# Masked cross-attention and ternary-weight quantized feed-forward block over 32 tiles

A Trainium2 kernel in raw Bass, and a series of changes to it. Each change is traced through the code, then its result is given.

The kernel runs 32 tiles through a five-stage software pipeline in which each step works on tiles p, f, m, n and o, one tile apart. Six steps are peeled, a `Fori` of six turns issues four steps each, and six more steps drain the pipeline. The weights are loaded ahead of the steps, then divided by their mean absolute value, rounded and clamped at the start of steps 1 and 3 through `weights1` and `weights2`. SP moves data, PE multiplies and transposes into PSUM, Act evaluates tanh, Gelu, square and absolute sums and some scalings and copies, and Pool and Vector do the remaining arithmetic. Most dependences inside the steps are carried by a semaphore whose threshold `done`, `before`, `landed` or `landed_before` computes from the tile number, and many buffers are rings of two or four slots.

## The inputs

The reference program's inputs, by name, type and shape:

~~~text
x: float32 [32, 128, 512]
ctx_2048: float32 [32, 128, 512]
mask_BxS2_bk0: bool [32, 128]
L0_ffn_w1: float32 [2048, 512]
L0_ffn_b1: float32 [2048]
L0_ffn_ln_g: float32 [2048]
L0_ffn_ln_b: float32 [2048]
L0_ffn_w2: float32 [512, 2048]
L0_ffn_b2: float32 [512]
~~~

## The kernel

This version passes the check below.

~~~python
from contextlib import ExitStack
import numpy as np
import concourse.bass as bass
from concourse import mybir
ALU = mybir.AluOpType
ACT = mybir.ActivationFunctionType
F32 = mybir.dt.float32
BF16 = mybir.dt.bfloat16
F16 = mybir.dt.float16
U8 = mybir.dt.uint8
AX_X = mybir.AxisListType.X
P = 128
UNROLL = 4
STAGES = 5
PEELED = 6
EPS = 1e-5
CLIP = 1e-5
QMAX = 127.0
MASKED = 1e30
FLOOR = 1e28
HALF_OFFSET = 1536.0
ROUND = 1.5 * 2.0 ** 23
MAGIC = ROUND + float(0x6600)
PARTS = 6
class Tile:
    def __init__(self, turn, place):
        self.turn, self.place, self.fixed = turn, place, isinstance(turn, int)
    def number(self):
        return self.turn * UNROLL + self.place
    def slot(self, ring):
        return self.place % ring
    def done(self, n=1, m=None):
        return self.turn * (UNROLL * n) + (self.place * n + (n if m is None else m))
    def before(self, back, n=1):
        return self.turn * (UNROLL * n) + (self.place + 1 - back) * n
    def has(self, back):
        if self.fixed:
            return self.number() >= back
        assert self.place >= back
        return True
    def landed(self, ring):
        return self.turn * (16 * UNROLL // ring) + 16 * (self.place // ring + 1)
    def landed_before(self, ring):
        return self.turn * (16 * UNROLL // ring) + 16 * (self.place // ring)
def build(nc, x_in, ctx_in, ctxT_in, mask_in, w1T_in, b1_in, g_in, b_in, w2T_in, b2_in, pick_in, out):
    NT, _, D = x_in.shape
    FF = w1T_in.shape[1]
    DC = D // P
    FC = FF // P
    HALF = FF // 2
    CH = 512
    SCALE = float(D) ** -0.5
    WN = D * FF
    WCOLS = WN // P
    WCH = 2048
    NWC = WCOLS // WCH
    assert NT % UNROLL == 0 and NT >= 2 * UNROLL and D == CH and FF == 4 * CH
    with ExitStack() as stack:
        def sb(name, shape, dt=F32):
            return stack.enter_context(nc.sbuf_tensor(name, shape, dt))
        def sem(name):
            return stack.enter_context(nc.semaphore(name))
        w1q = sb("w1q", [P, DC, FF], BF16)
        w2q = sb("w2q", [P, FC, D], BF16)
        w2raw = sb("w2raw", [P, WCOLS])
        gain = sb("gain", [P, FF])
        b2bc = sb("b2bc", [P, D])
        b1rows = sb("b1rows", [PARTS, FF], BF16)
        gbrows = sb("gbrows", [2 * PARTS, FF], BF16)
        pick = sb("pick", [2 * PARTS, 3])
        rawb = sb("rawb", [PARTS, FF])
        rawg = sb("rawg", [2 * PARTS, FF])
        ident = sb("ident", [P, P])
        ident_b = sb("ident_b", [P, P], BF16)
        ident_h = sb("ident_h", [P, P], F16)
        ones = sb("ones", [P, P])
        ones_b = sb("ones_b", [1, P], BF16)
        c_magic = sb("c_magic", [P, 1])
        c_less = sb("c_less", [P, 1])
        c_round = sb("c_round", [P, 1])
        c_neghalf = sb("c_neghalf", [P, 1])
        c_half = sb("c_half", [P, 1])
        wsum = sb("wsum", [P, 2, NWC])
        wtot = sb("wtot", [P, 2])
        wmean = sb("wmean", [P, 2])
        wscale = sb("wscale", [P, 2])
        w_half = sb("w_half", [P, 1])
        w_back = sb("w_back", [P, 1])
        w_out = sb("w_out", [P, 1])
        x = sb("x", [P, 4, D])
        ctx = sb("ctx", [P, 2, D])
        ctxT = sb("ctxT", [P, 2, DC, P])
        mask = sb("mask", [1, 2, P], U8)
        maskb = sb("maskb", [1, 2, P], BF16)
        xn = sb("xn", [P, 2, D])
        xnT = sb("xnT", [P, D])
        th = sb("th", [P, P])
        den = sb("den", [P, P])
        rden = sb("rden", [P, P])
        prob = sb("prob", [P, P])
        probT = sb("probT", [P, P])
        x1 = sb("x1", [P, 2, D])
        xc = sb("xc", [P, 2, D])
        x1b = sb("x1b", [P, 4, D])
        q1T = sb("q1T", [P, D], BF16)
        work = sb("work", [P, 4, FF])
        w1raw = work[:, :, :].rearrange("p a f -> p (a f)")
        hid = work[:, 0:2, :]
        yb = work[:, 2:4, :]
        q2T = sb("q2T", [P, FF], BF16)
        junk = sb("junk", [P, FF], BF16)
        outb = sb("outb", [P, 2, D])
        st1 = sb("st1", [P, 6])
        mv1 = sb("mv1", [P, 2])
        pv1 = sb("pv1", [P, 1])
        nm1 = sb("nm1", [P, 1])
        rs1 = sb("rs1", [P, 1])
        nmax = sb("nmax", [P, 1])
        nbias = sb("nbias", [P, 1])
        psum_p = sb("psum_p", [P, 1])
        psafe = sb("psafe", [P, 1])
        rsum = sb("rsum", [P, 1])
        st2 = sb("st2", [P, 6])
        mv2 = sb("mv2", [P, 2])
        nm2 = sb("nm2", [P, 1])
        pv2 = sb("pv2", [P, 1])
        rho = sb("rho", [P, 1])
        am1 = sb("am1", [P, 1])
        c1 = sb("c1", [P, 1])
        rc1 = sb("rc1", [P, 1])
        kq1 = sb("kq1", [P, 1])
        hinv = sb("hinv", [P, 2])
        back = sb("back", [P, 1])
        back_r = sb("back_r", [P, 1])
        bcols = sb("bcols", [P, PARTS], BF16)
        brows = sb("brows", [PARTS, P], BF16)
        gsum = sb("gsum", [P, 2])
        mstd = sb("mstd", [P, 2, 1])
        mstd_r = sb("mstd_r", [P, 2, 1])
        gcols = sb("gcols", [P, 2, PARTS], BF16)
        grows = sb("grows", [2 * PARTS, P], BF16)
        vsum = sb("vsum", [P, 1])
        ve = sb("ve", [P, 1])
        eve = sb("eve", [P, 2])
        ysum = sb("ysum", [P, 1])
        pk = sb("pk", [P, 1])
        kap = sb("kap", [P, 1])
        am2 = sb("am2", [P, 1])
        c2 = sb("c2", [P, 1])
        rc2 = sb("rc2", [P, 1])
        kq2 = sb("kq2", [P, 1])
        inv2 = sb("inv2", [P, 2])
        r0 = stack.enter_context(nc.psum_tensor("r0", [P, HALF], F32))
        r1 = stack.enter_context(nc.psum_tensor("r1", [P, HALF], F32))
        r2 = stack.enter_context(nc.psum_tensor("r2", [P, HALF], F32))
        ba = stack.enter_context(nc.psum_tensor("ba", [P, CH], F32))
        bb = stack.enter_context(nc.psum_tensor("bb", [P, CH], F32))
        z_ps = [r1, r0]
        c_ps = [r2, r1]
        t_ps = r2[:, :].bitcast(F16)
        acc = r0[:, 0:CH]
        xnT_ps = ba[:, :]
        probT_ps = ba[:, 0:P]
        q1T_ps = ba[:, 0:D // 2].bitcast(F16)
        brows_ps = ba[0:PARTS, 384:384 + P // 2].bitcast(BF16)
        score_ps = bb[:, 0:P]
        read_ps = bb[:, :]
        grows_ps = bb[0:2 * PARTS, 384:384 + P // 2].bitcast(BF16)
        tot_ps = ba[:, 0:2]
        s_w1 = sem("w1_landed"); s_w2 = sem("w2_landed"); s_gain = sem("gain_landed")
        s_b2 = sem("b2_landed"); s_rows = sem("rows_landed")
        s_const = sem("constants_set"); s_ident = sem("identities_set")
        s_wsum1 = sem("w1_sums"); s_wsum2 = sem("w2_sums")
        s_wtot = sem("weight_totals"); s_wall = sem("weight_sums_all"); s_wsc = sem("weight_scales")
        s_wmean = sem("weight_means"); s_wfac = sem("weight_factors")
        s_wr1 = sem("w1_rounded"); s_wc1 = sem("w1_clamped"); s_w1q = sem("w1_ready")
        s_wr2 = sem("w2_rounded"); s_wc2 = sem("w2_clamped"); s_w2q = sem("w2_ready")
        s_split = sem("row_split_steps")
        s_past = sem("waits_past")
        s_x = [sem(f"x_landed{i}") for i in range(4)]
        s_ctx = [sem(f"ctx_landed{i}") for i in range(2)]
        s_ctxT = [sem(f"ctxT_landed{i}") for i in range(2)]
        s_mask = [sem(f"mask_landed{i}") for i in range(2)]
        s_out = [sem(f"out_stored{i}") for i in range(2)]
        s_st1 = sem("x_stats"); s_mv1 = sem("x_mean_var"); s_pv1 = sem("x_var_eps")
        s_rs1 = sem("x_rstd"); s_xn = sem("xn_ready"); s_maskb = sem("mask_bias_ready")
        s_xnTp = sem("xn_transposed"); s_xnT = sem("xnT_ready"); s_score = sem("scores_ready")
        s_nmax = sem("row_max"); s_nb = sem("softmax_bias"); s_th = sem("softmax_tanh")
        s_den = sem("softmax_den"); s_rden = sem("softmax_rden"); s_prob = sem("probs_ready")
        s_psafe = sem("prob_sum_safe"); s_rsum = sem("prob_sum_inverse")
        s_pTp = sem("probs_transposed"); s_pT = sem("probT_ready"); s_read = sem("readout_ready")
        s_x1 = sem("x1_ready"); s_st2 = sem("x1_stats"); s_mv2 = sem("x1_mean_var")
        s_pv2 = sem("x1_var_eps"); s_rho = sem("rho_ready"); s_xc = sem("x1_centred")
        s_x1b = sem("x1_plus_b2"); s_am1 = sem("x1_absmax"); s_c1 = sem("q1_clip")
        s_rc1 = sem("q1_inverse"); s_kq1 = sem("q1_scale"); s_back = sem("b1_factor"); s_hinv = sem("z_scale")
        s_bsp = sem("b1_factor_parts"); s_q1 = sem("q1_ready")
        s_q1Tp = sem("q1_transposed"); s_q1T = sem("q1T_ready"); s_brow = sem("b1_rows_ready")
        s_z = sem("z_ready"); s_tz = sem("z_tanh"); s_silu = sem("silu_ready")
        s_gelu = sem("gelu_ready"); s_gm = sem("gelu_mean"); s_gv = sem("gelu_var_sum")
        s_gg = sem("gelu_gain"); s_ve = sem("gelu_var_eps"); s_std = sem("gelu_std")
        s_gsp = sem("norm_factor_parts"); s_eve = sem("gelu_eps_var_eps")
        s_growp = sem("norm_rows_transposed"); s_grow = sem("norm_rows_ready")
        s_c = sem("norm_offsets_ready"); s_y = sem("y_ready"); s_am2 = sem("y_absmax")
        s_ysq = sem("y_square_sum"); s_pk = sem("y_power"); s_kap = sem("kappa_ready")
        s_c2 = sem("q2_clip"); s_rc2 = sem("q2_inverse"); s_kq2 = sem("q2_scale"); s_q2 = sem("q2_ready")
        s_inv2 = sem("out_scale")
        s_q2Tp = sem("q2_transposed"); s_q2T = sem("q2T_ready"); s_acc = sem("acc_ready")
        s_o = sem("out_ready")
        SPLIT_STEPS = 16
        block = stack.enter_context(nc.Block())
        def settled(eng):
            eng.sem_inc(s_past, 1)
        def steps(eng, step, weights1=None, weights2=None):
            def tiles(turn, place):
                return [Tile(turn, place - k) for k in range(STAGES)]
            def peeled(s):
                return [t if 0 <= t.place < NT else None for t in tiles(0, s)]
            for s in range(PEELED):
                if s == 1 and weights1 is not None:
                    weights1()
                if s == 3 and weights2 is not None:
                    weights2()
                step(*peeled(s))
            turns = (NT - PEELED) // UNROLL
            with eng.Fori(0, turns) as turn:
                for u in range(UNROLL):
                    step(*tiles(turn, PEELED + u))
            for s in range(PEELED + turns * UNROLL, NT + STAGES - 1):
                step(*peeled(s))
        @block.sync
        def _(sp):
            def load_x(t):
                if t.has(4):
                    sp.wait_ge(s_x1, t.before(4))
                settled(sp)
                sp.dma_start(x[:, t.slot(4), :], x_in[t.number(), :, :]).then_inc(s_x[t.slot(4)], 16)
            def load_ctx(t):
                if t.has(2):
                    sp.wait_ge(s_score, t.before(2))
                settled(sp)
                sp.dma_start(ctxT[:, t.slot(2), :, :], ctxT_in[t.number(), :, :, :]).then_inc(s_ctxT[t.slot(2)], 16)
                if t.has(2):
                    sp.wait_ge(s_maskb, t.before(2))
                settled(sp)
                sp.dma_start(mask[:, t.slot(2), :], mask_in[t.number(), :, :]).then_inc(s_mask[t.slot(2)], 16)
                if t.has(2):
                    sp.wait_ge(s_read, t.before(2))
                settled(sp)
                sp.dma_start(ctx[:, t.slot(2), :], ctx_in[t.number(), :, :]).then_inc(s_ctx[t.slot(2)], 16)
            load_x(Tile(0, 0))
            load_x(Tile(0, 1))
            load_ctx(Tile(0, 0))
            sp.dma_start(work[:, :, :], w1T_in.rearrange("(c p) f -> p c f", p=P)).then_inc(s_w1, 16)
            for dst, src in ((rawb[:, :], b1_in.to_broadcast((PARTS, FF))), (rawg[0:PARTS, :], g_in.to_broadcast((PARTS, FF))),
                             (rawg[PARTS:2 * PARTS, :], b_in.to_broadcast((PARTS, FF))), (pick[:, :], pick_in)):
                sp.dma_start(dst, src).then_inc(s_rows, 16)
            sp.dma_start(b2bc[:, :], b2_in.to_broadcast((P, D))).then_inc(s_b2, 16)
            sp.dma_start(gain[:, :], g_in.to_broadcast((P, FF))).then_inc(s_gain, 16)
            sp.dma_start(w2raw[:, :].rearrange("p (c d) -> p c d", c=FC),
                         w2T_in.rearrange("(c p) d -> p c d", p=P)).then_inc(s_w2, 16)
            def store(t):
                sp.wait_ge(s_o, t.done())
                settled(sp)
                sp.dma_start(out[t.number(), :, :], outb[:, t.slot(2), :]).then_inc(s_out[t.slot(2)], 16)
            def step(p, f, m, n, o):
                if p is not None:
                    if not (p.fixed and p.place == 0):
                        load_ctx(p)
                    if not (p.fixed and p.place + 2 >= NT):
                        load_x(Tile(p.turn, p.place + 2))
                if o is not None:
                    store(o)
            steps(sp, step)
            for i in range(2):
                sp.wait_ge(s_out[i], 16 * (NT // 2))
        @block.tensor
        def _(pe):
            def weight_total(k):
                pe.wait_ge(s_const, 1)
                pe.wait_ge(s_wtot, k + 1)
                if k:
                    pe.wait_ge(s_pT, 2)
                pe.matmul(tot_ps[:, k:k + 1], ones[:, :], wtot[:, k:k + 1], start=True, stop=True).then_inc(s_wall, 1)
            def step(p, f, m, n, o):
                if f is not None:
                    if f.fixed and f.place == 0:
                        pe.wait_ge(s_ident, 3)
                    pe.wait_ge(s_xn, f.done())
                    pe.wait_ge(s_pT, f.before(1))
                    if f.fixed and f.place in (0, 2):
                        pe.wait_ge(s_wsc, f.place // 2 + 1)
                    for c in range(DC):
                        mm = pe.transpose(xnT_ps[:, c * P:(c + 1) * P], xn[:, f.slot(2), c * P:(c + 1) * P], ident[:, :])
                    mm.then_inc(s_xnTp, 1)
                if o is not None:
                    pe.wait_ge(s_q2, o.done(2))
                    pe.wait_ge(s_y, o.done(2, 1))
                    q2 = yb[:, o.slot(2), :].bitcast(F16).rearrange("p (n h) -> p n h", h=2)
                    for c in range(FC):
                        mm = pe.transpose(t_ps[:, c * P:(c + 1) * P], q2[:, c * P:(c + 1) * P, 0], ident_h[:, :])
                        if c == FC // 2 - 1 or c == FC - 1:
                            mm.then_inc(s_q2Tp, 1)
                if n is not None:
                    pe.wait_ge(s_gsp, n.done(4))
                    pe.wait_ge(s_x1, n.done() if n.fixed and n.place + 1 == NT else n.done() + 1)
                    pe.transpose(grows_ps, gcols[:, :, :].rearrange("p a b -> p (a b)"), ident_b[:, :]).then_inc(s_growp, 1)
                def second(o, c0, c1):
                    for c in range(c0, c1):
                        mm = pe.matmul(acc, q2T[:, c * P:(c + 1) * P], w2q[:, c, :], start=(c == 0), stop=(c == FC - 1))
                    return mm
                if o is not None:
                    pe.wait_ge(s_q2T, o.done(2, 1))
                    if o.fixed and o.place == 0:
                        pe.wait_ge(s_w2q, NWC)
                    pe.wait_ge(s_silu, SILU_BEFORE(o))
                    second(o, 0, FC // 2)
                if n is not None:
                    pe.wait_ge(s_grow, n.done())
                    for h in range(2):
                        if h == 0:
                            if n.has(1):
                                pe.wait_ge(s_q2T, n.before(1, 2))
                        else:
                            pe.wait_ge(s_silu, SILU_FIRST(n))
                        for c in range(2):
                            f0 = h * HALF + c * CH
                            mm = pe.matmul(c_ps[h][:, c * CH:(c + 1) * CH], grows[:, :], gbrows[:, f0:f0 + CH],
                                           start=True, stop=True)
                        mm.then_inc(s_c, 1)
                if f is not None:
                    pe.wait_ge(s_ctxT[f.slot(2)], f.landed(2))
                    pe.wait_ge(s_maskb, f.done())
                    pe.wait_ge(s_xnT, f.done())
                    pe.wait_ge(s_x1, f.before(1))
                    if n is not None:
                        pe.wait_ge(s_grow, n.done())
                    pe.matmul(score_ps, ones_b[:, :], maskb[:, f.slot(2), :], start=True, stop=False)
                    for c in range(DC):
                        mm = pe.matmul(score_ps, xnT[:, c * P:(c + 1) * P], ctxT[:, f.slot(2), c, :],
                                       start=False, stop=(c == DC - 1))
                    mm.then_inc(s_score, 1)
                if o is not None:
                    pe.wait_ge(s_q2T, o.done(2))
                    second(o, FC // 2, FC).then_inc(s_acc, 1)
                if m is not None:
                    pe.wait_ge(s_q1, m.done())
                    pe.wait_ge(s_bsp, m.done(4))
                    if f is not None:
                        pe.wait_ge(s_xnT, f.done())
                    else:
                        pe.wait_ge(s_pT, m.done())
                    q1 = xc[:, m.slot(2), :].bitcast(F16).rearrange("p (n h) -> p n h", h=2)
                    for c in range(DC):
                        pe.transpose(q1T_ps[:, c * P:(c + 1) * P], q1[:, c * P:(c + 1) * P, 0], ident_h[:, :])
                    pe.transpose(brows_ps, bcols[:, :], ident_b[:, :]).then_inc(s_q1Tp, 1)
                def first(m, h):
                    for c in range(2):
                        f0 = h * HALF + c * CH
                        pe.matmul(z_ps[h][:, c * CH:(c + 1) * CH], brows[:, :], b1rows[:, f0:f0 + CH],
                                  start=True, stop=False)
                    for k in range(DC):
                        for c in range(2):
                            f0 = h * HALF + c * CH
                            mm = pe.matmul(z_ps[h][:, c * CH:(c + 1) * CH], q1T[:, k * P:(k + 1) * P],
                                           w1q[:, k, f0:f0 + CH], start=False, stop=(k == DC - 1))
                    mm.then_inc(s_z, 1)
                if m is not None:
                    if m.fixed and m.place == 0:
                        pe.wait_ge(s_w1q, NWC)
                        pe.wait_ge(s_split, SPLIT_STEPS)
                    pe.wait_ge(s_q1T, m.done())
                    pe.wait_ge(s_brow, m.done())
                    if n is not None:
                        pe.wait_ge(s_y, n.done(2))
                    first(m, 0)
                if f is not None:
                    pe.wait_ge(s_prob, f.done())
                    if m is not None:
                        pe.wait_ge(s_brow, m.done())
                        pe.wait_ge(s_q1T, m.done())
                    pe.transpose(probT_ps, prob[:, :], ident[:, :]).then_inc(s_pTp, 1)
                if m is not None:
                    if o is not None:
                        pe.wait_ge(s_o, o.done())
                    else:
                        pe.wait_ge(s_silu, m.before(1, 2))
                    first(m, 1)
                if f is not None:
                    pe.wait_ge(s_ctx[f.slot(2)], f.landed(2))
                    pe.wait_ge(s_pT, f.done())
                    pe.wait_ge(s_nmax, f.done())
                    pe.wait_ge(s_th, f.done())
                    pe.matmul(read_ps, probT[:, :], ctx[:, f.slot(2), :], start=True, stop=True).then_inc(s_read, 1)
            def SILU_BEFORE(o):
                return min(o.done(2) + 2, 2 * NT) if o.fixed else o.done(2) + 2
            def SILU_FIRST(n):
                return n.done(2, 1)
            steps(pe, step, lambda: weight_total(0), lambda: weight_total(1))
        @block.scalar
        def _(act):
            def to_bf16(raw, dst, clamped, ready):
                flat = dst[:, :, :].rearrange("p a b -> p (a b)")
                for c in range(NWC):
                    act.wait_ge(clamped, c + 1)
                    act.activation(flat[:, c * WCH:(c + 1) * WCH], raw[:, c * WCH:(c + 1) * WCH], ACT.Identity,
                                   bias=c_round[:, 0:1]).then_inc(ready, 1)
            def weights1():
                to_bf16(w1raw, w1q, s_wc1, s_w1q)
            def weights2():
                act.wait_ge(s_w2, 16)
                act.wait_ge(s_gv, 1)
                for c in range(NWC):
                    act.wait_ge(s_wsum2, c)
                    act.activation(junk[:, :], w2raw[:, c * WCH:(c + 1) * WCH], ACT.Abs,
                                   accum_out=wsum[:, 1, c:c + 1]).then_inc(s_wsum2, 1)
                to_bf16(w2raw, w2q, s_wc2, s_w2q)
            act.wait_ge(s_const, 1)
            def step(p, f, m, n, o):
                if f is not None:
                    act.wait_ge(s_xnTp, f.done())
                    act.wait_ge(s_score, f.before(1))
                    act.activation(xnT[:, :], xnT_ps, ACT.Copy).then_inc(s_xnT, 1)
                if n is not None:
                    act.wait_ge(s_growp, n.done())
                    act.wait_ge(s_c, n.before(1, 2))
                    act.activation(grows[:, :], grows_ps, ACT.Copy).then_inc(s_grow, 1)
                if f is not None:
                    act.wait_ge(s_score, f.done())
                    act.wait_ge(s_nb, f.done())
                    act.wait_ge(s_prob, f.before(1))
                    act.activation(th[:, :], score_ps, ACT.Tanh, bias=nbias[:, 0:1], scale=SCALE / 2).then_inc(s_th, 1)
                if n is not None:
                    act.wait_ge(s_y, n.done(2))
                    act.wait_ge(s_pk, n.before(1))
                    if n.fixed and n.place == 0:
                        act.wait_ge(s_wsum2, NWC)
                    act.activation(junk[:, :], yb[:, n.slot(2), :], ACT.Square, accum_out=ysum[:, 0:1]).then_inc(s_ysq, 1)
                if m is not None:
                    act.wait_ge(s_q1Tp, m.done())
                    act.wait_ge(s_z, m.before(1, 2))
                    act.activation(q1T[:, :], q1T_ps, ACT.Identity, bias=c_less[:, 0:1]).then_inc(s_q1T, 1)
                    act.activation(brows[:, :], brows_ps, ACT.Copy).then_inc(s_brow, 1)
                def tanh_z(m, h):
                    act.wait_ge(s_z, m.done(2, 1 + h))
                    act.wait_ge(s_hinv, m.done())
                    if h == 0 and m.has(2):
                        act.wait_ge(s_gg, m.before(2, 2))
                        act.wait_ge(s_gv, m.before(2))
                    act.activation(hid[:, m.slot(2), h * HALF:(h + 1) * HALF], z_ps[h][:, :], ACT.Tanh,
                                   scale=hinv[:, m.slot(2):m.slot(2) + 1]).then_inc(s_tz, 1)
                if m is not None:
                    tanh_z(m, 0)
                if f is not None:
                    act.wait_ge(s_pTp, f.done())
                    act.wait_ge(s_read, f.before(1))
                    act.activation(probT[:, :], probT_ps, ACT.Copy).then_inc(s_pT, 1)
                if m is not None:
                    tanh_z(m, 1)
                    for h in range(2):
                        hh = hid[:, m.slot(2), h * HALF:(h + 1) * HALF]
                        act.wait_ge(s_silu, m.done(2, 1 + h))
                        act.wait_ge(s_gm, m.before(1))
                        act.activation(hh, hh, ACT.Gelu, scale=hinv[:, m.slot(2):m.slot(2) + 1],
                                       accum_out=gsum[:, h:h + 1]).then_inc(s_gelu, 1)
                if f is not None:
                    act.wait_ge(s_xc, f.done())
                    act.wait_ge(s_am1, f.done())
                    act.wait_ge(s_kq1, f.done())
                    act.activation(xc[:, f.slot(2), :], xc[:, f.slot(2), :], ACT.Identity, bias=c_magic[:, 0:1],
                                   scale=kq1[:, 0:1]).then_inc(s_q1, 1)
                if m is not None:
                    act.wait_ge(s_gm, m.done())
                    act.wait_ge(s_ve, m.before(1))
                    if n is not None:
                        act.wait_ge(s_ysq, n.done())
                    act.activation(junk[:, :], hid[:, m.slot(2), :], ACT.Square, bias=mstd[:, 0, 0:1],
                                   accum_out=vsum[:, 0:1]).then_inc(s_gv, 1)
            steps(act, step, weights1, weights2)
        @block.gpsimd
        def _(pool):
            pool.memset(ident[:, :], 0.0).then_inc(s_ident, 1)
            pool.wait_ge(s_ident, 1)
            pool.affine_select(out=ident[:, :], in_=ident[:, :], compare_op=ALU.not_equal, fill=1.0, base=0,
                               pattern=[[-1, P]], channel_multiplier=1).then_inc(s_ident, 1)
            for k, (tile, value) in enumerate(((c_magic, MAGIC), (c_less, -HALF_OFFSET), (c_round, -ROUND), (c_neghalf, -0.5),
                                (c_half, 0.5), (ones, 1.0))):
                mm = pool.memset(tile[:, :], value)
            pool.memset(ones_b[:, :], 1.0).then_inc(s_const, 1)
            def round_weights(raw, k, ready):
                pool.wait_ge(s_wsc, k + 1)
                for c in range(NWC):
                    ww = raw[:, c * WCH:(c + 1) * WCH]
                    pool.tensor_scalar(ww, ww, wscale[:, k:k + 1], ROUND, ALU.mult, ALU.add).then_inc(ready, 1)
            def weights1():
                round_weights(w1raw, 0, s_wr1)
                pool.wait_ge(s_gain, 16)
                pool.wait_ge(s_b2, 16)
            def weights2():
                round_weights(w2raw, 1, s_wr2)
            def step(p, f, m, n, o):
                if p is not None:
                    pool.wait_ge(s_mv1, p.done())
                    pool.wait_ge(s_xn, p.before(1))
                    settled(pool)
                    pool.tensor_scalar(pv1[:, :], mv1[:, 1:2], 1.0, EPS, ALU.mult, ALU.add).then_inc(s_pv1, 1)
                    pool.tensor_scalar(nm1[:, :], mv1[:, 0:1], -1.0, 0.0, ALU.mult, ALU.add).then_inc(s_pv1, 1)
                    pool.wait_ge(s_pv1, p.done(2))
                    pool.tensor_tensor(rs1[:, :], pv1[:, :], c_neghalf[:, :], ALU.pow).then_inc(s_rs1, 1)
                    pool.wait_ge(s_rs1, p.done())
                    if p.has(2):
                        pool.wait_ge(s_xnTp, p.before(2))
                    settled(pool)
                    pool.tensor_scalar(xn[:, p.slot(2), :], x[:, p.slot(4), :], nm1[:, 0:1], rs1[:, 0:1],
                                       ALU.add, ALU.mult).then_inc(s_xn, 1)
                    pool.wait_ge(s_mask[p.slot(2)], p.landed(2))
                    if p.has(2):
                        pool.wait_ge(s_score, p.before(2))
                    settled(pool)
                    pool.tensor_scalar(maskb[:, p.slot(2), :], mask[:, p.slot(2), :], MASKED, -MASKED,
                                       ALU.mult, ALU.add).then_inc(s_maskb, 1)
                if n is not None:
                    pool.wait_ge(s_ysq, n.done())
                    pool.wait_ge(s_eve, n.done())
                    pool.wait_ge(s_kap, n.before(1))
                    settled(pool)
                    pool.tensor_scalar(pk[:, :], ysum[:, :], 1.0 / FF, eve[:, n.slot(2):n.slot(2) + 1],
                                       ALU.mult, ALU.add).then_inc(s_pk, 1)
                    pool.wait_ge(s_pk, n.done())
                    pool.wait_ge(s_kq2, n.before(1))
                    pool.tensor_tensor(kap[:, :], pk[:, :], c_neghalf[:, :], ALU.pow).then_inc(s_kap, 1)
                if f is not None:
                    pool.wait_ge(s_mv2, f.done())
                    settled(pool)
                    pool.tensor_scalar(nm2[:, :], mv2[:, 0:1], -1.0, 0.0, ALU.mult, ALU.add).then_inc(s_pv2, 1)
                    pool.tensor_scalar(pv2[:, :], mv2[:, 1:2], 1.0 + EPS, EPS * EPS, ALU.mult, ALU.add).then_inc(s_pv2, 1)
                    pool.wait_ge(s_pv2, f.done(2))
                    pool.wait_ge(s_q1Tp, f.before(2)) if f.has(2) else None
                    settled(pool)
                    pool.tensor_scalar(xc[:, f.slot(2), :], x1[:, f.slot(2), :], nm2[:, 0:1], 1.0,
                                       ALU.add, ALU.mult).then_inc(s_xc, 1)
                    pool.wait_ge(s_kq1, f.before(1))
                    pool.tensor_tensor(rho[:, :], pv2[:, :], c_neghalf[:, :], ALU.pow).then_inc(s_rho, 1)
                if n is not None:
                    pool.wait_ge(s_kq2, n.done())
                    pool.wait_ge(s_am2, n.done())
                    for h in range(2):
                        yy = yb[:, n.slot(2), h * HALF:(h + 1) * HALF]
                        settled(pool)
                        pool.tensor_scalar(yy, yy, kq2[:, 0:1], MAGIC, ALU.mult, ALU.add).then_inc(s_q2, 1)
                if f is not None:
                    if f.has(4):
                        pool.wait_ge(s_o, f.before(4))
                    pool.tensor_tensor(x1b[:, f.slot(4), :], x1[:, f.slot(2), :], b2bc[:, :], ALU.add).then_inc(s_x1b, 1)
                if m is not None:
                    for h in range(2):
                        pool.wait_ge(s_gelu, m.done(2, 1 + h))
                        if h == 0:
                            if m.has(2):
                                pool.wait_ge(s_q2Tp, m.before(2, 2))
                        pool.tensor_tensor(yb[:, m.slot(2), h * HALF:(h + 1) * HALF],
                                           hid[:, m.slot(2), h * HALF:(h + 1) * HALF],
                                           gain[:, h * HALF:(h + 1) * HALF], ALU.mult).then_inc(s_gg, 1)
                    pool.wait_ge(s_ve, m.done())
                    pool.wait_ge(s_gsp, m.before(1, 4))
                    pool.tensor_tensor(mstd[:, 1, :], ve[:, :], c_half[:, :], ALU.pow).then_inc(s_std, 1)
            steps(pool, step, weights1, weights2)
        @block.vector
        def _(dve):
            dve.wait_ge(s_ident, 2)
            dve.tensor_copy(ident_b[:, :], ident[:, :])
            dve.tensor_copy(ident_h[:, :], ident[:, :]).then_inc(s_ident, 1)
            def scale_of(k):
                dve.wait_ge(s_wall, k + 1)
                dve.tensor_scalar(wmean[:, k:k + 1], tot_ps[:, k:k + 1], 1.0 / WN, CLIP, ALU.mult, ALU.max).then_inc(s_wmean, 1)
                dve.wait_ge(s_wmean, k + 1)
                if k == 0:
                    dve.tensor_scalar(w_half[:, :], wmean[:, 0:1], 0.5 / QMAX, None, ALU.mult).then_inc(s_wfac, 1)
                else:
                    dve.tensor_scalar(w_out[:, :], wmean[:, 1:2], 1.0 / QMAX, None, ALU.mult).then_inc(s_wfac, 1)
                dve.reciprocal(wscale[:, k:k + 1], wmean[:, k:k + 1]).then_inc(s_wsc, 1)
            def clamp(raw, rounded, clamped):
                for c in range(NWC):
                    dve.wait_ge(rounded, c + 1)
                    ww = raw[:, c * WCH:(c + 1) * WCH]
                    dve.tensor_scalar(ww, ww, ROUND - 1.0, ROUND + 1.0, ALU.max, ALU.min).then_inc(clamped, 1)
            def split_rows():
                dve.wait_ge(s_rows, 64)
                done = 0
                def then(ins):
                    nonlocal done
                    done += 1
                    ins.then_inc(s_split, 1)
                    dve.wait_ge(s_split, done)
                for raw, rows, K in ((rawb[:, :], b1rows[:, :], PARTS), (rawg[:, :], gbrows[:, :], 2 * PARTS)):
                    part = q2T[0:K, :]
                    then(dve.tensor_copy(part, raw))
                    then(dve.tensor_scalar(rows, part, pick[0:K, 0:1], None, ALU.mult))
                    then(dve.tensor_tensor(raw, raw, part, ALU.subtract))
                    then(dve.tensor_copy(part, raw))
                    then(dve.scalar_tensor_tensor(out=rows, in0=part, scalar=pick[0:K, 1:2], in1=rows,
                                                  op0=ALU.mult, op1=ALU.add))
                    then(dve.tensor_tensor(raw, raw, part, ALU.subtract))
                    then(dve.tensor_copy(part, raw))
                    then(dve.scalar_tensor_tensor(out=rows, in0=part, scalar=pick[0:K, 2:3], in1=rows,
                                                  op0=ALU.mult, op1=ALU.add))
                assert done == SPLIT_STEPS
            def weights1():
                dve.wait_ge(s_w1, 16)
                for c in range(NWC):
                    dve.tensor_reduce(wsum[:, 0, c:c + 1], w1raw[:, c * WCH:(c + 1) * WCH], AX_X, ALU.add,
                                      apply_absolute_value=True).then_inc(s_wsum1, 1)
                dve.wait_ge(s_wsum1, NWC)
                dve.tensor_reduce(wtot[:, 0:1], wsum[:, 0, :], AX_X, ALU.add).then_inc(s_wtot, 1)
                scale_of(0)
                dve.wait_ge(s_wsc, 1)
                dve.tensor_scalar(w_back[:, :], wscale[:, 0:1], QMAX, None, ALU.mult).then_inc(s_wfac, 1)
                split_rows()
                clamp(w1raw, s_wr1, s_wc1)
            def weights2():
                dve.wait_ge(s_wsum2, NWC)
                dve.tensor_reduce(wtot[:, 1:2], wsum[:, 1, :], AX_X, ALU.add).then_inc(s_wtot, 1)
                scale_of(1)
                clamp(w2raw, s_wr2, s_wc2)
            def parts(v, rest, cols, done, at, first):
                q = len(v.shape) == 3
                pre = (slice(None), slice(None)) if q else (slice(None),)
                wide = lambda a, n: a.to_broadcast((P, 2, n) if q else (P, n))
                dve.tensor_copy(cols[pre + (slice(0, 3),)], wide(v, 3)).then_inc(done, 1)
                dve.wait_ge(done, at(1))
                dve.tensor_tensor(rest, v, cols[pre + (slice(0, 1),)], ALU.subtract).then_inc(done, 1)
                dve.wait_ge(done, at(2))
                dve.tensor_copy(cols[pre + (slice(3, 5),)], wide(rest, 2)).then_inc(done, 1)
                dve.wait_ge(done, at(3))
                dve.tensor_tensor(cols[pre + (slice(5, 6),)], rest, cols[pre + (slice(3, 4),)], ALU.subtract).then_inc(done, 1)
            def step(p, f, m, n, o):
                if o is not None:
                    dve.wait_ge(s_acc, o.before(1))
                    for h in range(2):
                        dve.wait_ge(s_q2Tp, o.done(2, 1 + h))
                        dve.tensor_scalar(q2T[:, h * HALF:(h + 1) * HALF], t_ps[:, h * HALF:(h + 1) * HALF],
                                          -HALF_OFFSET, None, ALU.add).then_inc(s_q2T, 1)
                if p is not None:
                    dve.wait_ge(s_x[p.slot(4)], p.landed(4))
                    dve.bn_stats(st1[:, :], x[:, p.slot(4), :]).then_inc(s_st1, 1)
                    dve.wait_ge(s_st1, p.done())
                    dve.wait_ge(s_pv1, p.before(1, 2))
                    settled(dve)
                    dve.bn_aggr(mv1[:, :], st1[:, :]).then_inc(s_mv1, 1)
                if n is not None:
                    dve.wait_ge(s_std, n.done())
                    dve.wait_ge(s_growp, n.before(1))
                    parts(mstd[:, :, :], mstd_r[:, :, :], gcols[:, :, :], s_gsp, lambda k: n.done(4, k), 0)
                    for h in range(2):
                        dve.wait_ge(s_gg, n.done(2, 1 + h))
                        dve.wait_ge(s_c, n.done(2, 1 + h))
                        yy = yb[:, n.slot(2), h * HALF:(h + 1) * HALF]
                        dve.tensor_tensor(yy, yy, c_ps[h][:, :], ALU.add).then_inc(s_y, 1)
                if f is not None:
                    dve.wait_ge(s_score, f.done())
                    dve.tensor_reduce(nmax[:, :], score_ps, AX_X, ALU.max, negate=True).then_inc(s_nmax, 1)
                    dve.wait_ge(s_nmax, f.done())
                    dve.wait_ge(s_th, f.before(1))
                    dve.tensor_scalar(nbias[:, :], nmax[:, :], FLOOR, SCALE / 2, ALU.min, ALU.mult).then_inc(s_nb, 1)
                if n is not None:
                    dve.wait_ge(s_y, n.done(2))
                    dve.tensor_reduce(am2[:, :], yb[:, n.slot(2), :], AX_X, ALU.max,
                                      apply_absolute_value=True).then_inc(s_am2, 1)
                if f is not None:
                    dve.wait_ge(s_th, f.done())
                    dve.tensor_scalar(den[:, :], th[:, :], -1.0, 1.0, ALU.mult, ALU.add).then_inc(s_den, 1)
                    dve.wait_ge(s_den, f.done())
                    dve.reciprocal(rden[:, :], den[:, :]).then_inc(s_rden, 1)
                    dve.wait_ge(s_rden, f.done())
                    dve.wait_ge(s_pTp, f.before(1))
                    dve.scalar_tensor_tensor(out=prob[:, :], in0=th[:, :], scalar=1.0, in1=rden[:, :], op0=ALU.add,
                                             op1=ALU.mult, accum_out=psum_p[:, 0:1]).then_inc(s_prob, 1)
                    dve.wait_ge(s_prob, f.done())
                    dve.tensor_scalar(psafe[:, :], psum_p[:, :], 0.5, None, ALU.max).then_inc(s_psafe, 1)
                    dve.wait_ge(s_psafe, f.done())
                    dve.reciprocal(rsum[:, :], psafe[:, :]).then_inc(s_rsum, 1)
                if o is not None:
                    dve.wait_ge(s_acc, o.done())
                    dve.wait_ge(s_x1b, o.done())
                    dve.wait_ge(s_inv2, o.done())
                    dve.wait_ge(s_out[o.slot(2)], o.landed_before(2))
                    dve.scalar_tensor_tensor(out=outb[:, o.slot(2), :], in0=acc, scalar=inv2[:, o.slot(2):o.slot(2) + 1],
                                             in1=x1b[:, o.slot(4), :], op0=ALU.mult, op1=ALU.add).then_inc(s_o, 1)
                if m is not None:
                    for h in range(2):
                        dve.wait_ge(s_tz, m.done(2, 1 + h))
                        hh = hid[:, m.slot(2), h * HALF:(h + 1) * HALF]
                        dve.scalar_tensor_tensor(out=hh, in0=hh, scalar=1.0, in1=z_ps[h][:, :], op0=ALU.add,
                                                 op1=ALU.mult).then_inc(s_silu, 1)
                if n is not None:
                    dve.wait_ge(s_am2, n.done())
                    dve.wait_ge(s_kap, n.done())
                    dve.tensor_scalar(c2[:, :], am2[:, :], kap[:, 0:1], CLIP, ALU.mult, ALU.max).then_inc(s_c2, 1)
                    dve.wait_ge(s_c2, n.done())
                    dve.reciprocal(rc2[:, :], c2[:, :]).then_inc(s_rc2, 1)
                    dve.wait_ge(s_rc2, n.done())
                    dve.wait_ge(s_q2, n.before(1, 2))
                    dve.tensor_scalar(kq2[:, :], rc2[:, :], kap[:, 0:1], QMAX, ALU.mult, ALU.mult).then_inc(s_kq2, 1)
                    dve.wait_ge(s_wfac, 3)
                    dve.tensor_scalar(inv2[:, n.slot(2):n.slot(2) + 1], c2[:, :], w_out[:, 0:1], None,
                                      ALU.mult).then_inc(s_inv2, 1)
                if f is not None:
                    dve.wait_ge(s_read, f.done())
                    dve.wait_ge(s_rsum, f.done())
                    if f.has(2):
                        dve.wait_ge(s_x1b, f.before(2))
                    dve.scalar_tensor_tensor(out=x1[:, f.slot(2), :], in0=read_ps, scalar=rsum[:, 0:1],
                                             in1=x[:, f.slot(4), :], op0=ALU.mult, op1=ALU.add).then_inc(s_x1, 1)
                    dve.wait_ge(s_x1, f.done())
                    dve.bn_stats(st2[:, :], x1[:, f.slot(2), :]).then_inc(s_st2, 1)
                    dve.wait_ge(s_st2, f.done())
                    dve.wait_ge(s_pv2, f.before(1, 2))
                    settled(dve)
                    dve.bn_aggr(mv2[:, :], st2[:, :]).then_inc(s_mv2, 1)
                if m is not None:
                    dve.wait_ge(s_gelu, m.done(2))
                    dve.wait_ge(s_gv, m.before(1))
                    dve.tensor_scalar(mstd[:, 0, :], gsum[:, 0:1], gsum[:, 1:2], -1.0 / FF, ALU.add, ALU.mult).then_inc(s_gm, 1)
                if f is not None:
                    dve.wait_ge(s_xc, f.done())
                    dve.tensor_reduce(am1[:, :], xc[:, f.slot(2), :], AX_X, ALU.max,
                                      apply_absolute_value=True).then_inc(s_am1, 1)
                    dve.wait_ge(s_am1, f.done())
                    dve.wait_ge(s_rho, f.done())
                    dve.tensor_scalar(c1[:, :], am1[:, :], rho[:, 0:1], CLIP, ALU.mult, ALU.max).then_inc(s_c1, 1)
                    dve.wait_ge(s_c1, f.done())
                    dve.reciprocal(rc1[:, :], c1[:, :]).then_inc(s_rc1, 1)
                    dve.wait_ge(s_rc1, f.done())
                    dve.wait_ge(s_q1, f.before(1))
                    dve.tensor_scalar(kq1[:, :], rc1[:, :], rho[:, 0:1], QMAX, ALU.mult, ALU.mult).then_inc(s_kq1, 1)
                    if f.has(2):
                        dve.wait_ge(s_gelu, f.before(2, 2))
                    dve.tensor_scalar(hinv[:, f.slot(2):f.slot(2) + 1], c1[:, :], w_half[:, 0:1], None,
                                      ALU.mult).then_inc(s_hinv, 1)
                    dve.tensor_scalar(back[:, :], rc1[:, :], w_back[:, 0:1], None, ALU.mult).then_inc(s_back, 1)
                    dve.wait_ge(s_back, f.done())
                    dve.wait_ge(s_q1Tp, f.before(1))
                    parts(back[:, :], back_r[:, :], bcols[:, :], s_bsp, lambda k: f.done(4, k), 0)
                if m is not None:
                    dve.wait_ge(s_gv, m.done())
                    dve.wait_ge(s_std, m.before(1))
                    dve.tensor_scalar(ve[:, :], vsum[:, :], 1.0 / FF, EPS, ALU.mult, ALU.add).then_inc(s_ve, 1)
                    dve.wait_ge(s_ve, m.done())
                    dve.tensor_scalar(eve[:, m.slot(2):m.slot(2) + 1], ve[:, :], EPS, None, ALU.mult).then_inc(s_eve, 1)
            steps(dve, step, weights1, weights2)
_OUT = ((32, 128, 512), "float32")
def kernel(**inputs):
    import concourse.bacc as _bacc
    from concourse.bass_utils import run_bass_kernel_spmd as _run
    nc = _bacc.Bacc("TRN2", target_bir_lowering=False, num_devices=1)
    ctx = np.asarray(inputs["ctx_2048"])
    B, M, D = ctx.shape
    FF = np.asarray(inputs["L0_ffn_w1"]).shape[0]
    pick = np.zeros((2 * PARTS, 3), np.float32)
    for r in range(2 * PARTS):
        pick[r, (0, 1, 2, 0, 1, 0)[r % PARTS]] = 1.0
    laid = {
        "x": inputs["x"],
        "ctx": ctx,
        "ctxT": ctx.reshape(B, M, D // P, P).transpose(0, 3, 2, 1),
        "mask": np.asarray(inputs["mask_BxS2_bk0"]).reshape(B, 1, M),
        "w1T": np.asarray(inputs["L0_ffn_w1"]).T,
        "b1": np.asarray(inputs["L0_ffn_b1"]).reshape(1, FF),
        "g": np.asarray(inputs["L0_ffn_ln_g"]).reshape(1, FF),
        "b": np.asarray(inputs["L0_ffn_ln_b"]).reshape(1, FF),
        "w2T": np.asarray(inputs["L0_ffn_w2"]).T,
        "b2": np.asarray(inputs["L0_ffn_b2"]).reshape(1, D),
        "pick": pick,
    }
    arrays, args = {}, []
    for name, a in laid.items():
        a = np.ascontiguousarray(a)
        arrays[f"in_{name}_dram"] = a
        args.append(nc.dram_tensor(f"in_{name}_dram", a.shape, mybir.dt.from_np(a.dtype), kind="ExternalInput").ap())
    args.append(nc.dram_tensor("out_0_dram", _OUT[0], F32, kind="ExternalOutput").ap())
    build(nc, *args)
    r = _run(nc, [arrays], core_ids=[0])
    return r.results[0]["out_0_dram"]
~~~

## The check

Each version is built for the chip and then run in the instruction-level simulator with its race detector on. The run must end, and the outputs must be finite and agree with the reference within bounds. A version can fail by a data race (a PSUM bank conflict among them), a semaphore race, a deadlock, NaN or inf, wrong values, a read of memory that it has not written, or a refusal by the build. The simulator fills memory that was never written with NaN and refuses most reads of bytes that still belong to an earlier tile.

## Change 1, to the kernel above

~~~diff
--- before.py
+++ after.py
@@ -12,7 +12,6 @@
 P = 128
 UNROLL = 4
 STAGES = 5
-PEELED = 6
 EPS = 1e-5
 CLIP = 1e-5
 QMAX = 127.0
@@ -36,7 +35,7 @@
     def has(self, back):
         if self.fixed:
             return self.number() >= back
-        assert self.place >= back
+        assert self.place >= back - 1
         return True
     def landed(self, ring):
         return self.turn * (16 * UNROLL // ring) + 16 * (self.place // ring + 1)
@@ -176,7 +175,6 @@
         s_wr1 = sem("w1_rounded"); s_wc1 = sem("w1_clamped"); s_w1q = sem("w1_ready")
         s_wr2 = sem("w2_rounded"); s_wc2 = sem("w2_clamped"); s_w2q = sem("w2_ready")
         s_split = sem("row_split_steps")
-        s_past = sem("waits_past")
         s_x = [sem(f"x_landed{i}") for i in range(4)]
         s_ctx = [sem(f"ctx_landed{i}") for i in range(2)]
         s_ctxT = [sem(f"ctxT_landed{i}") for i in range(2)]
@@ -209,23 +207,22 @@
         SPLIT_STEPS = 16
         block = stack.enter_context(nc.Block())
         def settled(eng):
-            eng.sem_inc(s_past, 1)
+            eng.wait_ge(s_const, 1)
         def steps(eng, step, weights1=None, weights2=None):
             def tiles(turn, place):
                 return [Tile(turn, place - k) for k in range(STAGES)]
             def peeled(s):
                 return [t if 0 <= t.place < NT else None for t in tiles(0, s)]
-            for s in range(PEELED):
+            for s in range(UNROLL):
                 if s == 1 and weights1 is not None:
                     weights1()
                 if s == 3 and weights2 is not None:
                     weights2()
                 step(*peeled(s))
-            turns = (NT - PEELED) // UNROLL
-            with eng.Fori(0, turns) as turn:
+            with eng.Fori(0, NT // UNROLL - 1) as turn:
                 for u in range(UNROLL):
-                    step(*tiles(turn, PEELED + u))
-            for s in range(PEELED + turns * UNROLL, NT + STAGES - 1):
+                    step(*tiles(turn, UNROLL + u))
+            for s in range(NT, NT + STAGES - 1):
                 step(*peeled(s))
         @block.sync
         def _(sp):
@@ -270,7 +267,15 @@
                         load_x(Tile(p.turn, p.place + 2))
                 if o is not None:
                     store(o)
-            steps(sp, step)
+            def tiles(turn, place):
+                return [Tile(turn, place - k) for k in range(STAGES)]
+            for s in range(UNROLL):
+                step(*[t if t.place >= 0 else None for t in tiles(0, s)])
+            with sp.Fori(0, NT // UNROLL - 2) as turn:
+                for u in range(UNROLL):
+                    step(*tiles(turn, UNROLL + u))
+            for s in range(NT - UNROLL, NT + STAGES - 1):
+                step(*[t if 0 <= t.place < NT else None for t in tiles(0, s)])
             for i in range(2):
                 sp.wait_ge(s_out[i], 16 * (NT // 2))
         @block.tensor
@@ -310,7 +315,7 @@
                     return mm
                 if o is not None:
                     pe.wait_ge(s_q2T, o.done(2, 1))
-                    if o.fixed and o.place == 0:
+                    if o.fixed or o.place == 0:
                         pe.wait_ge(s_w2q, NWC)
                     pe.wait_ge(s_silu, SILU_BEFORE(o))
                     second(o, 0, FC // 2)
@@ -408,9 +413,7 @@
                 to_bf16(w1raw, w1q, s_wc1, s_w1q)
             def weights2():
                 act.wait_ge(s_w2, 16)
-                act.wait_ge(s_gv, 1)
                 for c in range(NWC):
-                    act.wait_ge(s_wsum2, c)
                     act.activation(junk[:, :], w2raw[:, c * WCH:(c + 1) * WCH], ACT.Abs,
                                    accum_out=wsum[:, 1, c:c + 1]).then_inc(s_wsum2, 1)
                 to_bf16(w2raw, w2q, s_wc2, s_w2q)
@@ -432,8 +435,6 @@
                 if n is not None:
                     act.wait_ge(s_y, n.done(2))
                     act.wait_ge(s_pk, n.before(1))
-                    if n.fixed and n.place == 0:
-                        act.wait_ge(s_wsum2, NWC)
                     act.activation(junk[:, :], yb[:, n.slot(2), :], ACT.Square, accum_out=ysum[:, 0:1]).then_inc(s_ysq, 1)
                 if m is not None:
                     act.wait_ge(s_q1Tp, m.done())
@@ -471,8 +472,6 @@
                 if m is not None:
                     act.wait_ge(s_gm, m.done())
                     act.wait_ge(s_ve, m.before(1))
-                    if n is not None:
-                        act.wait_ge(s_ysq, n.done())
                     act.activation(junk[:, :], hid[:, m.slot(2), :], ACT.Square, bias=mstd[:, 0, 0:1],
                                    accum_out=vsum[:, 0:1]).then_inc(s_gv, 1)
             steps(act, step, weights1, weights2)
@@ -762,7 +761,7 @@
         "x": inputs["x"],
         "ctx": ctx,
         "ctxT": ctx.reshape(B, M, D // P, P).transpose(0, 3, 2, 1),
-        "mask": np.asarray(inputs["mask_BxS2_bk0"]).reshape(B, 1, M),
+        "mask": np.asarray(inputs["mask_BxS2_bk0"]).view(np.uint8).reshape(B, 1, M),
         "w1T": np.asarray(inputs["L0_ffn_w1"]).T,
         "b1": np.asarray(inputs["L0_ffn_b1"]).reshape(1, FF),
         "g": np.asarray(inputs["L0_ffn_ln_g"]).reshape(1, FF),
~~~

The change peels four steps instead of six, gives `sync` its own shorter loop, makes `settled` wait on `s_const`, drops Act's waits between `junk` writers, and views the mask as bytes. Two things are to be checked: whether every pair of Act writes to `junk` is ordered or needs no order, and whether `has`, `before` and the loop bounds give right thresholds for every tile.

Step 2 on Act ends with the `ACT.Square` of `hid`, which writes `junk[:, :]` and increments `s_gv`. It waited for `s_gm` at 1, raised by Vector after `s_gelu` reached 2, so Act has proof of completion only as far as its second `ACT.Gelu` pass. Step 3 opens with `weights2()`: `act.wait_ge(s_w2, 16)` concerns a DMA, and pass c = 0 then writes `junk[:, :]`. The Trainium skill (ScalarE: Activation LUTs) states that back-to-back ACTIVATEs overlap, so these two writes are unordered. Passes 1 to 3 are equally unguarded against one another, but come later in the stream. A chip would not be harmed, since `junk` is a discarded output; the detector's rule is broken.

The ranges run 4, 7 × 4 and 4 steps, 36 in all; `sync` runs 4, 6 × 4 and 8. The tightest `has` is `f.has(4)` at place 3, where `before(4)` is 4·turn, exactly the outputs that free that `x1b` slot. These thresholds hold, and the race on `junk` remains.

Verdict: it fails with a data race.

Result: the version failed with a data race.

~~~text
RaceCondition: Single-core race (core 0)
WRITE(junk) without proper synchronization with prior op WRITE(junk) which is Activation instruction #19, but this WRITE is only synchronized with Activation instructions through #17.
Prior Instruction I-1274 : ACT Activation wait:S[gelu_var_eps]>=0 out=[dt.bfloat16@junk_set:[[2048, 128], [1, 2048]], dt.float32@vsum_set:[[1, 128], [1, 1]]] in=[dt.float32@work_set:[[8192, 128], [1, 2048]], dt.float32@mstd_set:[[2, 128], [1, 1]], 1, 0] func=ActivationFunctionType.Square  update:S[gelu_var_sum]++1
Current Instruction I-1276 : ACT Activation wait:S[w2_landed]>=16 out=[dt.bfloat16@junk_set:[[2048, 128], [1, 2048]], dt.float32@wsum_set+4:[[8, 128], [1, 1]]] in=[dt.float32@w2raw_set:[[8192, 128], [1, 2048]], 0, 1, 0] func=ActivationFunctionType.Abs  update:S[w2_sums]++1
~~~

## Change 2, to the kernel above

~~~diff
--- before.py
+++ after.py
@@ -408,9 +408,7 @@
                 to_bf16(w1raw, w1q, s_wc1, s_w1q)
             def weights2():
                 act.wait_ge(s_w2, 16)
-                act.wait_ge(s_gv, 1)
                 for c in range(NWC):
-                    act.wait_ge(s_wsum2, c)
                     act.activation(junk[:, :], w2raw[:, c * WCH:(c + 1) * WCH], ACT.Abs,
                                    accum_out=wsum[:, 1, c:c + 1]).then_inc(s_wsum2, 1)
                 to_bf16(w2raw, w2q, s_wc2, s_w2q)
~~~

The change removes the wait on `s_gv` before the `ACT.Abs` passes over `w2raw` and the wait on `s_wsum2` between those passes. Two things are to be checked: whether the writes to `junk` by these passes and by the earlier `ACT.Square` may follow one another without a wait, and whether `s_wsum2` at `NWC` still means that all of `wsum[:, 1, :]` is written.

Act's last instruction of step 2 is the `ACT.Square` of `hid` for tile 0, with output `junk[:, :]`. Its own wait on `s_gm` at 1 follows Vector's wait on `s_gelu` at 2, so what Act knows to be finished stops at the second `ACT.Gelu`. Next in its stream is `weights2()`: `act.wait_ge(s_w2, 16)`, satisfied by a load from SP, and then the `ACT.Abs` pass with c = 0, again into `junk[:, :]`. The Trainium skill (ScalarE: Activation LUTs) states that consecutive ACTIVATEs overlap. The Square's completion is therefore not established when the Abs pass writes the same bytes: a write-after-write race. Passes c = 1, 2 and 3 race with their predecessors too, but c = 0 is issued first.

Each of the four passes carries `then_inc(s_wsum2, 1)` and `NWC` is 8192 / 2048 = 4, so a count of 4 still means that all of `wsum[:, 1, :]` is written. That place holds. On a chip the discarded `junk` would do no harm; the detector's rule on unordered writes is what breaks.

Verdict: it fails with a data race.

Result: the version failed with a data race.

~~~text
RaceCondition: Single-core race (core 0)
WRITE(junk) without proper synchronization with prior op WRITE(junk) which is Activation instruction #19, but this WRITE is only synchronized with Activation instructions through #17.
Prior Instruction I-1688 : ACT Activation wait:S[gelu_var_eps]>=0 out=[dt.bfloat16@junk_set:[[2048, 128], [1, 2048]], dt.float32@vsum_set:[[1, 128], [1, 1]]] in=[dt.float32@work_set:[[8192, 128], [1, 2048]], dt.float32@mstd_set:[[2, 128], [1, 1]], 1, 0] func=ActivationFunctionType.Square  update:S[gelu_var_sum]++1
Current Instruction I-1690 : ACT Activation wait:S[w2_landed]>=16 out=[dt.bfloat16@junk_set:[[2048, 128], [1, 2048]], dt.float32@wsum_set+4:[[8, 128], [1, 1]]] in=[dt.float32@w2raw_set:[[8192, 128], [1, 2048]], 0, 1, 0] func=ActivationFunctionType.Abs  update:S[w2_sums]++1
~~~

## Change 3, to the kernel above

~~~diff
--- before.py
+++ after.py
@@ -12,7 +12,6 @@
 P = 128
 UNROLL = 4
 STAGES = 5
-PEELED = 6
 EPS = 1e-5
 CLIP = 1e-5
 QMAX = 127.0
@@ -36,7 +35,7 @@
     def has(self, back):
         if self.fixed:
             return self.number() >= back
-        assert self.place >= back
+        assert self.place >= back - 1
         return True
     def landed(self, ring):
         return self.turn * (16 * UNROLL // ring) + 16 * (self.place // ring + 1)
@@ -215,17 +214,16 @@
                 return [Tile(turn, place - k) for k in range(STAGES)]
             def peeled(s):
                 return [t if 0 <= t.place < NT else None for t in tiles(0, s)]
-            for s in range(PEELED):
+            for s in range(UNROLL):
                 if s == 1 and weights1 is not None:
                     weights1()
                 if s == 3 and weights2 is not None:
                     weights2()
                 step(*peeled(s))
-            turns = (NT - PEELED) // UNROLL
-            with eng.Fori(0, turns) as turn:
+            with eng.Fori(0, NT // UNROLL - 1) as turn:
                 for u in range(UNROLL):
-                    step(*tiles(turn, PEELED + u))
-            for s in range(PEELED + turns * UNROLL, NT + STAGES - 1):
+                    step(*tiles(turn, UNROLL + u))
+            for s in range(NT, NT + STAGES - 1):
                 step(*peeled(s))
         @block.sync
         def _(sp):
@@ -270,7 +268,15 @@
                         load_x(Tile(p.turn, p.place + 2))
                 if o is not None:
                     store(o)
-            steps(sp, step)
+            def tiles(turn, place):
+                return [Tile(turn, place - k) for k in range(STAGES)]
+            for s in range(UNROLL):
+                step(*[t if t.place >= 0 else None for t in tiles(0, s)])
+            with sp.Fori(0, NT // UNROLL - 2) as turn:
+                for u in range(UNROLL):
+                    step(*tiles(turn, UNROLL + u))
+            for s in range(NT - UNROLL, NT + STAGES - 1):
+                step(*[t if 0 <= t.place < NT else None for t in tiles(0, s)])
             for i in range(2):
                 sp.wait_ge(s_out[i], 16 * (NT // 2))
         @block.tensor
@@ -310,7 +316,7 @@
                     return mm
                 if o is not None:
                     pe.wait_ge(s_q2T, o.done(2, 1))
-                    if o.fixed and o.place == 0:
+                    if o.fixed or o.place == 0:
                         pe.wait_ge(s_w2q, NWC)
                     pe.wait_ge(s_silu, SILU_BEFORE(o))
                     second(o, 0, FC // 2)
@@ -432,8 +438,6 @@
                 if n is not None:
                     act.wait_ge(s_y, n.done(2))
                     act.wait_ge(s_pk, n.before(1))
-                    if n.fixed and n.place == 0:
-                        act.wait_ge(s_wsum2, NWC)
                     act.activation(junk[:, :], yb[:, n.slot(2), :], ACT.Square, accum_out=ysum[:, 0:1]).then_inc(s_ysq, 1)
                 if m is not None:
                     act.wait_ge(s_q1Tp, m.done())
@@ -471,8 +475,6 @@
                 if m is not None:
                     act.wait_ge(s_gm, m.done())
                     act.wait_ge(s_ve, m.before(1))
-                    if n is not None:
-                        act.wait_ge(s_ysq, n.done())
                     act.activation(junk[:, :], hid[:, m.slot(2), :], ACT.Square, bias=mstd[:, 0, 0:1],
                                    accum_out=vsum[:, 0:1]).then_inc(s_gv, 1)
             steps(act, step, weights1, weights2)
@@ -762,7 +764,7 @@
         "x": inputs["x"],
         "ctx": ctx,
         "ctxT": ctx.reshape(B, M, D // P, P).transpose(0, 3, 2, 1),
-        "mask": np.asarray(inputs["mask_BxS2_bk0"]).reshape(B, 1, M),
+        "mask": np.asarray(inputs["mask_BxS2_bk0"]).view(np.uint8).reshape(B, 1, M),
         "w1T": np.asarray(inputs["L0_ffn_w1"]).T,
         "b1": np.asarray(inputs["L0_ffn_b1"]).reshape(1, FF),
         "g": np.asarray(inputs["L0_ffn_ln_g"]).reshape(1, FF),
~~~

The change peels four steps instead of six, gives `sync` its own shorter loop, repeats the `s_w2q` wait, drops two Act waits before `junk` writes, and views the mask as bytes. Two things are to be checked: whether `has`, `before` and the loop bounds cover every tile once with right thresholds, and whether each `ACT.Square` write to `junk` is ordered after the previous `junk` write wherever order is needed.

The ranges of `steps` run 4, 7 × 4 and 4 steps, covering 0 to 35. `sync` runs 4, 6 × 4 and 8, so its fixed tail stops `load_x` at tile 31. In the loop, p, f, m, n and o start at places 4, 3, 2, 1 and 0. `f.has(4)` alone meets `back - 1`: `before(4)` is then 4·turn, zero on turn 0 and afterwards exactly the outputs that free that `x1b` slot. Tile 0 as o now arrives on turn 0, where `o.place == 0` takes the `s_w2q` wait. Tiles and thresholds are right.

The Abs passes keep their waits. Act's `s_wc2` waits follow Vector's `dve.wait_ge(s_wsum2, NWC)` through `s_wtot`, `s_wall`, `s_wsc` and `s_wr2`, so the first Square of `yb` follows all four passes. The Square of `hid` waits for `s_gm`, issued by Vector after `s_kap`, which Pool raises after `s_ysq`. The next Square of `yb` waits for `s_y`, reached through `s_gv`, `s_ve` and `s_std`. Every `junk` write is ordered. `view(np.uint8)` keeps one byte per element for the `U8` tile.

Verdict: it passes the check.

Result: the version passed the check.

## Change 4, to the kernel above

~~~diff
--- before.py
+++ after.py
@@ -432,8 +432,6 @@
                 if n is not None:
                     act.wait_ge(s_y, n.done(2))
                     act.wait_ge(s_pk, n.before(1))
-                    if n.fixed and n.place == 0:
-                        act.wait_ge(s_wsum2, NWC)
                     act.activation(junk[:, :], yb[:, n.slot(2), :], ACT.Square, accum_out=ysum[:, 0:1]).then_inc(s_ysq, 1)
                 if m is not None:
                     act.wait_ge(s_q1Tp, m.done())
@@ -471,8 +469,6 @@
                 if m is not None:
                     act.wait_ge(s_gm, m.done())
                     act.wait_ge(s_ve, m.before(1))
-                    if n is not None:
-                        act.wait_ge(s_ysq, n.done())
                     act.activation(junk[:, :], hid[:, m.slot(2), :], ACT.Square, bias=mstd[:, 0, 0:1],
                                    accum_out=vsum[:, 0:1]).then_inc(s_gv, 1)
             steps(act, step, weights1, weights2)
~~~

The change removes Act's wait on `s_wsum2` before the first `ACT.Square` of `yb` and its wait on `s_ysq` before the `ACT.Square` of `hid`. Two things are to be checked: whether successive Act writes to `junk` are ordered by other waits or need no order, and whether `ysum` and `vsum` are still complete when `s_ysq` and `s_gv` release their readers.

Before tile 0's Square of `yb`, Act runs `to_bf16` in `weights2`, which waits for `s_wc2` up to 4. Vector's clamps need Pool's `s_wr2`, Pool needs `s_wsc` at 2, and that comes through `s_wall` and `s_wtot` after `dve.wait_ge(s_wsum2, NWC)`. All four Abs passes are therefore complete. Within a step, the Square of `hid` waits for `s_gm` at `m.done()`. Vector issues that increment after `dve.wait_ge(s_kap, n.done())`, and Pool raised `s_kap` after waiting for `s_ysq` and `s_pk`. In the next step, the Square of `yb` waits for `s_y`; Vector's adds follow `s_std`, which follows `s_ve`, which follows `s_gv`. Each `junk` write is ordered behind the previous one.

`ysum` and `vsum` are the `accum_out` of the very activations that carry `s_ysq` and `s_gv`, so each increment marks its own sum as written. Pool reads `ysum` behind `s_ysq` at `n.done()`, and Act rewrites it only behind `s_pk` at `n.before(1)`. Vector reads `vsum` behind `s_gv`, and Act rewrites it behind `s_ve` at `m.before(1)`. Both readers get complete sums.

Verdict: it passes the check.

Result: the version passed the check.

## Change 5, to the kernel above

~~~diff
--- before.py
+++ after.py
@@ -215,7 +215,7 @@
                 return [Tile(turn, place - k) for k in range(STAGES)]
             def peeled(s):
                 return [t if 0 <= t.place < NT else None for t in tiles(0, s)]
-            for s in range(PEELED):
+            for s in range(UNROLL):
                 if s == 1 and weights1 is not None:
                     weights1()
                 if s == 3 and weights2 is not None:
@@ -270,7 +270,15 @@
                         load_x(Tile(p.turn, p.place + 2))
                 if o is not None:
                     store(o)
-            steps(sp, step)
+            def tiles(turn, place):
+                return [Tile(turn, place - k) for k in range(STAGES)]
+            for s in range(UNROLL):
+                step(*[t if t.place >= 0 else None for t in tiles(0, s)])
+            with sp.Fori(0, NT // UNROLL - 2) as turn:
+                for u in range(UNROLL):
+                    step(*tiles(turn, UNROLL + u))
+            for s in range(NT - UNROLL, NT + STAGES - 1):
+                step(*[t if 0 <= t.place < NT else None for t in tiles(0, s)])
             for i in range(2):
                 sp.wait_ge(s_out[i], 16 * (NT // 2))
         @block.tensor
@@ -408,9 +416,7 @@
                 to_bf16(w1raw, w1q, s_wc1, s_w1q)
             def weights2():
                 act.wait_ge(s_w2, 16)
-                act.wait_ge(s_gv, 1)
                 for c in range(NWC):
-                    act.wait_ge(s_wsum2, c)
                     act.activation(junk[:, :], w2raw[:, c * WCH:(c + 1) * WCH], ACT.Abs,
                                    accum_out=wsum[:, 1, c:c + 1]).then_inc(s_wsum2, 1)
                 to_bf16(w2raw, w2q, s_wc2, s_w2q)
@@ -432,8 +438,6 @@
                 if n is not None:
                     act.wait_ge(s_y, n.done(2))
                     act.wait_ge(s_pk, n.before(1))
-                    if n.fixed and n.place == 0:
-                        act.wait_ge(s_wsum2, NWC)
                     act.activation(junk[:, :], yb[:, n.slot(2), :], ACT.Square, accum_out=ysum[:, 0:1]).then_inc(s_ysq, 1)
                 if m is not None:
                     act.wait_ge(s_q1Tp, m.done())
~~~

The change shortens the first loop in `steps` to `UNROLL` steps, gives `sync` its own loop, and drops Act's waits on `s_gv` and `s_wsum2` around `junk` writes. Two things are to be checked: whether the three ranges in `steps` together run every step once and match those of `sync`, and whether the Act writes to `junk` in `weights2` and `step` are ordered wherever order is needed.

The first range issues steps 0 to 3, while the `Fori` still starts at `PEELED + u` with (32 − 6) // 4 = 6 turns: steps 6 to 29, then 30 to 35. Steps 4 and 5 are missing on PE, Act, Pool and Vector, 34 steps against 4 + 24 + 8 = 36 on `sync`. At step 6 Vector would wait for `s_acc` at 2 with 0 made by PE, PE for `s_xn` at 6 with 4 made by Pool, and Pool for `s_mv1` at 7 with 4 made by Vector: a closed circle.

Act meets the other place earlier, on entering step 3. Its `ACT.Square` of `hid` in step 2 writes `junk[:, :]`, behind a wait on `s_gm` that proves completion only as far as the second `ACT.Gelu` pass. `weights2()` then waits for `s_w2`, a DMA, and its `ACT.Abs` pass c = 0 writes `junk[:, :]`. Queue order is not completion, so the writes race, and this needs nothing beyond step 2 and the load. A chip would lose nothing by this race, `junk` being discarded; the detector's rule is broken first.

Verdict: it fails with a data race.

Result: the version failed with a data race.

~~~text
RaceCondition: Single-core race (core 0)
WRITE(junk) without proper synchronization with prior op WRITE(junk) which is Activation instruction #19, but this WRITE is only synchronized with Activation instructions through #17.
Prior Instruction I-1477 : ACT Activation wait:S[gelu_var_eps]>=0 out=[dt.bfloat16@junk_set:[[2048, 128], [1, 2048]], dt.float32@vsum_set:[[1, 128], [1, 1]]] in=[dt.float32@work_set:[[8192, 128], [1, 2048]], dt.float32@mstd_set:[[2, 128], [1, 1]], 1, 0] func=ActivationFunctionType.Square  update:S[gelu_var_sum]++1
Current Instruction I-1479 : ACT Activation wait:S[w2_landed]>=16 out=[dt.bfloat16@junk_set:[[2048, 128], [1, 2048]], dt.float32@wsum_set+4:[[8, 128], [1, 1]]] in=[dt.float32@w2raw_set:[[8192, 128], [1, 2048]], 0, 1, 0] func=ActivationFunctionType.Abs  update:S[w2_sums]++1
~~~
